# A change to a kernel

A Trainium2 kernel in Tile for eight cores. Each change is traced through the code before it is run; then its result is given, and at the end why.

## The inputs

From the reference program:

~~~python
kernel_name = 'mk_adaln_ffn_d1_seqx_r4_062ded'
~~~

The reference program's inputs, by name, type and shape, before any split over the cores:

~~~text
x: bfloat16 [64, 64, 256]
cond_8: bfloat16 [64, 8]
L0_cond_W_base: bfloat16 [256, 256]
L0_cond_b_base: bfloat16 [256]
L0_cond_As: bfloat16 [8, 16, 256]
L0_cond_Bs: bfloat16 [8, 256, 16]
L0_ffn_gate_w: bfloat16 [8, 256]
L0_ffn_w_gate: bfloat16 [8, 256, 352]
L0_ffn_w_up: bfloat16 [8, 256, 352]
L0_ffn_w_down: bfloat16 [8, 352, 256]
L0_ffn_sw_gate: bfloat16 [256, 704]
L0_ffn_sw_up: bfloat16 [256, 704]
L0_ffn_sw_down: bfloat16 [704, 256]
~~~

## The kernel

This version passes the check below.

~~~python
import concourse.bass as bass
import concourse.tile as tile
from concourse import mybir
from concourse.libnrt import (
    PhysicalAddress,
    get_dma_mask_from_physical,
    logical_to_physical_core_id,
)
from concourse.masks import make_identity
BF = mybir.dt.bfloat16
F32 = mybir.dt.float32
ACT = mybir.ActivationFunctionType
OP = mybir.AluOpType
AX = mybir.AxisListType
ET = mybir.EngineType
C = 56
NC8 = [list(range(8))]
def input_shard_spec():
    ax = ("core_a", "core_b", "hbm")
    return {"x": (ax, None, None), "cond_8": (ax, None)}
def kernel(tc, ins, outs):
    nc = tc.nc
    out = outs[0].rearrange("b s d -> (b s) d")
    x = ins["x"].rearrange("b s d -> (b s) d")
    with (
        tc.sbuf_pool(name="const", bufs=1) as cp,
        tc.sbuf_pool(name="work", bufs=3) as wp,
        tc.psum_pool(name="ps", bufs=1) as pp,
    ):
        xs = cp.tile([128, 4, 256], BF, name="xs")
        nc.sync.dma_start(out=xs[:], in_=x.rearrange("(t p) d -> p t d", p=128))
        wb = cp.tile([128, 2, 256], BF, name="wb")
        nc.scalar.dma_start(out=wb[:], in_=ins["L0_cond_W_base"].rearrange("(k p) c -> p k c", p=128))
        As = cp.tile([128, 256], BF, name="As")
        nc.sync.dma_start(out=As[:], in_=ins["L0_cond_As"].rearrange("e r c -> (e r) c"))
        Bs = cp.tile([128, 2, 8, 16], BF, name="Bs")
        for k in range(2):
            nc.scalar.dma_start(out=Bs[:, k], in_=ins["L0_cond_Bs"][:, k * 128:(k + 1) * 128, :].rearrange("e o r -> o e r"))
        cw = cp.tile([8, 8], BF, name="cw")
        nc.sync.dma_start(out=cw[:], in_=ins["cond_8"][:, :])
        gw = cp.tile([8, 256], BF, name="gw")
        nc.sync.dma_start(out=gw[:], in_=ins["L0_ffn_gate_w"][:, :])
        bb = cp.tile([128, 2], BF, name="bb")
        nc.sync.dma_start(out=bb[:], in_=ins["L0_cond_b_base"].rearrange("(k p) -> p k", p=128))
        swg = cp.tile([128, 2, 704], BF, name="swg")
        nc.sync.dma_start(out=swg[:], in_=ins["L0_ffn_sw_gate"].rearrange("(k p) f -> p k f", p=128))
        swu = cp.tile([128, 2, 704], BF, name="swu")
        nc.sync.dma_start(out=swu[:], in_=ins["L0_ffn_sw_up"].rearrange("(k p) f -> p k f", p=128))
        swd = cp.tile([128, 6, 256], BF, name="swd")
        nc.sync.dma_start(out=swd[:, 0:5], in_=ins["L0_ffn_sw_down"][0:640, :].rearrange("(k p) d -> p k d", p=128))
        nc.sync.dma_start(out=swd[0:64, 5], in_=ins["L0_ffn_sw_down"][640:704, :])
        wg = cp.tile([128, 8, 2, 384], BF, name="wg")
        wu = cp.tile([128, 8, 2, 384], BF, name="wu")
        for w in (wg, wu):
            nc.gpsimd.memset(w[:, :, :, 352:384], 0.0)
        wd = cp.tile([128, 8, 3, 256], BF, name="wd")
        for e in range(8):
            nc.sync.dma_start(out=wg[:, e, :, 0:352], in_=ins["L0_ffn_w_gate"][e].rearrange("(k p) f -> p k f", p=128))
            nc.sync.dma_start(out=wu[:, e, :, 0:352], in_=ins["L0_ffn_w_up"][e].rearrange("(k p) f -> p k f", p=128))
            nc.sync.dma_start(out=wd[:, e, 0:2], in_=ins["L0_ffn_w_down"][e, 0:256].rearrange("(k p) d -> p k d", p=128))
            nc.sync.dma_start(out=wd[0:96, e, 2], in_=ins["L0_ffn_w_down"][e, 256:352])
        ident = cp.tile([128, 128], BF, name="ident")
        make_identity(nc, ident[:])
        ut = cp.tile([128, 128], BF, name="ut")
        nc.gpsimd.memset(ut[:], 1.0)
        nc.gpsimd.affine_select(out=ut[:], in_=ut[:], compare_op=OP.is_gt, fill=0.0, base=0, pattern=[[1, 128]], channel_multiplier=-1)
        iof = cp.tile([128, C], F32, name="iof")
        nc.gpsimd.iota(iof[:], pattern=[[1, C]], base=1, channel_multiplier=0, allow_small_or_imprecise_dtypes=True)
        ioc = cp.tile([128, C], BF, name="ioc")
        nc.gpsimd.tensor_copy(ioc[:], iof[:])
        two8 = cp.tile([8, 8], BF, name="two8")
        nc.vector.tensor_scalar(out=two8[:], in0=ident[0:8, 0:8], scalar1=2.0, scalar2=None, op0=OP.mult)
        bbf = cp.tile([128, 2], F32, name="bbf")
        nc.vector.tensor_copy(bbf[:], bb[:])
        pW = pp.tile([128, 2, 256], BF, name="pW")
        for m in range(2):
            for c in range(2):
                nc.tensor.transpose(pW[:, c, m * 128:(m + 1) * 128], wb[:, m, c * 128:(c + 1) * 128], ident[:])
        WT = cp.tile([128, 2, 256], BF, name="WT")
        nc.vector.tensor_copy(WT[:], pW[:])
        pA = pp.tile([128, 4, 128], BF, name="pA")
        for c in range(2):
            nc.tensor.transpose(pA[:, c], As[:, c * 128:(c + 1) * 128], ident[:])
            nc.tensor.transpose(pA[:, 2 + c], Bs[:, c].rearrange("p e r -> p (e r)"), ident[:])
        AB = cp.tile([128, 4, 128], BF, name="AB")
        nc.vector.tensor_copy(AB[:], pA[:])
        pX = pp.tile([128, 2, 512], BF, name="pX", tag="pW")
        for t in range(4):
            for c in range(2):
                nc.tensor.transpose(pX[:, c, t * 128:(t + 1) * 128], xs[:, t, c * 128:(c + 1) * 128], ident[:])
        xT = cp.tile([128, 2, 512], BF, name="xT")
        nc.vector.tensor_copy(xT[:], pX[:])
        pG = pp.tile([128, 2, 8], BF, name="pG", tag="pA")
        for c in range(2):
            nc.tensor.transpose(pG[:, c], gw[:, c * 128:(c + 1) * 128], ident[0:8, 0:8])
        gT = cp.tile([128, 2, 8], BF, name="gT")
        nc.vector.tensor_copy(gT[:], pG[:])
        cwx = cp.tile([8, 8, 16], BF, name="cwx")
        nc.vector.tensor_copy(cwx[:], cw[:].unsqueeze(2).to_broadcast([8, 8, 16]))
        pS = pp.tile([128, 8], F32, name="pS", tag="pA")
        nc.tensor.matmul(pS[:], cwx[:].rearrange("p e r -> p (e r)"), two8[:], start=True, stop=True)
        wx = cp.tile([128, 8], F32, name="wx")
        nc.vector.tensor_copy(wx[:], pS[:])
        pH = pp.tile([128, 512], F32, name="pH", tag="pg", bufs=2)
        for c in range(2):
            nc.tensor.matmul(pH[:], AB[:, c], xT[:, c], start=(c == 0), stop=(c == 1))
        hs = cp.tile([128, 512], BF, name="hs")
        nc.vector.tensor_tensor(
            out=hs[:].rearrange("p (b s) -> p b s", b=8),
            in0=pH[:].rearrange("p (b s) -> p b s", b=8),
            in1=wx[:].unsqueeze(2).to_broadcast([128, 8, 64]),
            op=OP.mult,
        )
        xp = cp.tile([128, 2, 512], BF, name="xp")
        for m in range(2):
            pY = pp.tile([128, 512], F32, name="pY", tag="pu", bufs=2)
            for c in range(2):
                nc.tensor.matmul(pY[:], WT[:, c, m * 128:(m + 1) * 128], xT[:, c], start=(c == 0), stop=False)
            nc.tensor.matmul(pY[:], AB[:, 2 + m], hs[:], start=False, stop=True)
            nc.scalar.activation(xp[:, m], pY[:], ACT.Identity, bias=bbf[:, m:m + 1])
        pL = pp.tile([128, 4, 8], F32, name="pL", tag="pA")
        for t in range(4):
            for c in range(2):
                nc.tensor.matmul(pL[:, t], xp[:, c, t * 128:(t + 1) * 128], gT[:, c], start=(c == 0), stop=(c == 1))
        lg = cp.tile([128, 4, 8], F32, name="lg")
        nc.vector.tensor_copy(lg[:], pL[:])
        mx = cp.tile([128, 4, 8], F32, name="mx")
        ix = cp.tile([128, 4, 8], mybir.dt.uint32, name="ix")
        for t in range(4):
            nc.vector.max(mx[:, t], lg[:, t])
            nc.vector.max_index(ix[:, t], mx[:, t], lg[:, t])
        ixf = cp.tile([128, 4, 2], F32, name="ixf")
        nc.vector.tensor_copy(ixf[:], ix[:, :, 0:2])
        io8 = cp.tile([128, 8], F32, name="io8")
        nc.gpsimd.iota(io8[:], pattern=[[1, 8]], base=0, channel_multiplier=0, allow_small_or_imprecise_dtypes=True)
        m0 = cp.tile([128, 4, 8], F32, name="m0")
        m1 = cp.tile([128, 4, 8], F32, name="m1")
        for j, mm in ((0, m0), (1, m1)):
            nc.vector.tensor_tensor(
                out=mm[:], in0=io8[:].unsqueeze(1).to_broadcast([128, 4, 8]),
                in1=ixf[:, :, j:j + 1].to_broadcast([128, 4, 8]), op=OP.is_equal)
        mask = cp.tile([128, 4, 8], F32, name="mask")
        nc.vector.tensor_tensor(out=mask[:], in0=m0[:], in1=m1[:], op=OP.add)
        ls = cp.tile([128, 4, 8], F32, name="ls")
        nc.vector.tensor_tensor(out=ls[:], in0=lg[:], in1=mx[:, :, 0:1].to_broadcast([128, 4, 8]), op=OP.subtract)
        ex = cp.tile([128, 4, 8], F32, name="ex")
        nc.scalar.activation(ex[:], ls[:], ACT.Exp)
        Z = cp.tile([128, 4], F32, name="Z")
        nc.vector.tensor_reduce(out=Z[:], in_=ex[:], axis=AX.X, op=OP.add)
        nc.vector.tensor_tensor(out=ex[:], in0=ex[:], in1=mask[:], op=OP.mult)
        den = cp.tile([128, 4], F32, name="den")
        nc.vector.tensor_reduce(out=den[:], in_=ex[:], axis=AX.X, op=OP.add)
        nc.vector.scalar_tensor_tensor(out=den[:], in0=Z[:], scalar=1e-20, in1=den[:], op0=OP.mult, op1=OP.add)
        nc.vector.reciprocal(den[:], den[:])
        comb = cp.tile([128, 4, 8], F32, name="comb")
        nc.vector.scalar_tensor_tensor(out=comb[:], in0=ex[:], scalar=2.5, in1=den[:].unsqueeze(2).to_broadcast([128, 4, 8]), op0=OP.mult, op1=OP.mult)
        maskb = cp.tile([128, 32], BF, name="maskb")
        nc.vector.tensor_copy(maskb[:], mask[:].rearrange("p t e -> p (t e)"))
        pP = pp.tile([128, 32], F32, name="pP", tag="pA")
        nc.tensor.matmul(pP[:], ut[:], maskb[:], start=True, stop=True)
        q = cp.tile([128, 4, 8], F32, name="q")
        nc.vector.scalar_tensor_tensor(out=q[:].rearrange("p t e -> p (t e)"), in0=pP[:], scalar=1.0, in1=mask[:].rearrange("p t e -> p (t e)"), op0=OP.add, op1=OP.mult)
        pT = pp.tile([128, 4, 256], BF, name="pT", tag="pW")
        for t in range(4):
            for c in range(2):
                nc.tensor.transpose(pT[:, t, c * 128:(c + 1) * 128], xp[:, c, t * 128:(t + 1) * 128], ident[:])
        xk = cp.tile([128, 4, 256], BF, name="xk")
        nc.scalar.copy(xk[:], pT[:])
        acc = cp.tile([128, 4, 256], F32, name="acc")
        fin = cp.tile([128, 4, 256], BF, name="fin")
        gs = []
        for j in range(6):
            lo, hi = j * 128, min(704, (j + 1) * 128)
            m = hi - lo
            pg = pp.tile([128, 512], F32, name="pg", tag="pg", bufs=2)
            pu = pp.tile([128, 512], F32, name="pu", tag="pu", bufs=2)
            for c in range(2):
                nc.tensor.matmul(pg[:m], swg[:, c, lo:hi], xp[:, c], start=(c == 0), stop=(c == 1))
            for c in range(2):
                nc.tensor.matmul(pu[:m], swu[:, c, lo:hi], xp[:, c], start=(c == 0), stop=(c == 1))
            sg = wp.tile([128, 512], BF, name="sg", tag="sg")
            nc.scalar.activation(sg[:m], pg[:m], ACT.Silu)
            gg = wp.tile([128, 512], BF, name="gg", tag="gg", bufs=6)
            nc.vector.tensor_tensor(out=gg[:m], in0=pu[:m], in1=sg[:m], op=OP.mult)
            gs.append((gg, m))
        for h in range(2):
            po = pp.tile([128, 2, 256], F32, name="po", tag="po", bufs=2)
            for tt in range(2):
                t = h * 2 + tt
                for j, (gg, m) in enumerate(gs):
                    nc.tensor.matmul(po[:, tt], gg[:m, t * 128:(t + 1) * 128], swd[:m, j], start=(j == 0), stop=(j == len(gs) - 1))
            nc.vector.tensor_tensor(out=acc[:, 2 * h:2 * h + 2], in0=po[:], in1=xs[:, 2 * h:2 * h + 2], op=OP.add)
        S = [cp.tile([128, 8, C], BF, name=f"S{t}") for t in range(4)]
        Sw = [cp.tile([128, 8, 64], BF, name=f"Sw{t}") for t in range(4)]
        for t in range(4):
            nc.gpsimd.memset(Sw[t][:], 0.0)
        for t in range(4):
            nc.vector.tensor_tensor(out=S[t][:], in0=ioc[:].unsqueeze(1).to_broadcast([128, 8, C]),
                                    in1=q[:, t].unsqueeze(2).to_broadcast([128, 8, C]), op=OP.is_equal)
            nc.gpsimd.tensor_tensor(out=Sw[t][:, :, 0:C], in0=S[t][:], in1=comb[:, t].unsqueeze(2).to_broadcast([128, 8, C]), op=OP.mult)
        xg = [cp.tile([128, 2, 8, 2, C], BF, name=f"xg{g}") for g in range(2)]
        for t in range(4):
            for c in range(2):
                pX2 = pp.tile([128, 8, C], F32, name="pX2", tag="pA" if c else "pW")
                nc.tensor.matmul(pX2[:].rearrange("p e c -> p (e c)"), xk[:, t, c * 128:(c + 1) * 128], S[t][:].rearrange("p e c -> p (e c)"), start=True, stop=True)
                dst = xg[t // 2][:, c, :, t % 2, :]
                if c:
                    nc.vector.tensor_copy(dst, pX2[:])
                else:
                    nc.scalar.copy(dst, pX2[:])
        ggb = [cp.tile([128, 3, 2, 64], BF, name=f"ggb{i}") for i in range(4)]
        for i in range(4):
            nc.gpsimd.memset(ggb[i][:], 0.0)
        recv = cp.tile([128, 4, 8, 256], BF, name="recv")
        with tc.collective(replica_groups=NC8, shared_outs=[recv[:]], sems=4) as cc:
            for g in range(2):
                Y = cp.tile([128, 8, 256], BF, name=f"Y{g}")
                ST = cp.tile([128, 8, 128], BF, name=f"ST{g}")
                for e in range(8):
                    pg = pp.tile([128, 3, 2 * C], F32, name="pg", tag="pg", bufs=2)
                    pu = pp.tile([128, 3, 2 * C], F32, name="pu", tag="pu", bufs=2)
                    for w, p in ((wg, pg), (wu, pu)):
                        for j in range(3):
                            for c in range(2):
                                nc.tensor.matmul(p[:, j], w[:, e, c, j * 128:(j + 1) * 128], xg[g][:, c, e].rearrange("p t c -> p (t c)"), start=(c == 0), stop=(c == 1))
                    sg = wp.tile([128, 3, 2 * C], BF, name="sgr", tag="sgr")
                    nc.scalar.activation(sg[:], pg[:], ACT.Silu)
                    gg = ggb[e % 4]
                    nc.vector.tensor_tensor(out=gg[:, :, :, 0:C], in0=pu[:].rearrange("p j (t c) -> p j t c", t=2), in1=sg[:].rearrange("p j (t c) -> p j t c", t=2), op=OP.mult)
                    po = pp.tile([128, 256], F32, name="poy", tag="po", bufs=2)
                    for j in range(3):
                        m = 128 if j < 2 else 96
                        nc.tensor.matmul(po[:], gg[:m, j].rearrange("p t c -> p (t c)"), wd[:m, e, j], start=(j == 0), stop=(j == 2))
                    if e % 2:
                        nc.vector.tensor_copy(Y[:, e], po[:])
                    else:
                        nc.scalar.copy(Y[:, e], po[:])
                for tt in range(2):
                    t = 2 * g + tt
                    pT2 = pp.tile([128, 4, 128], BF, name="pT2", tag="pA" if tt else "pW")
                    for i in range(4):
                        nc.tensor.transpose(pT2[:, i], Sw[t][:, 2 * i:2 * i + 2].rearrange("p e c -> p (e c)"), ident[:])
                    for h in range(2):
                        eng = nc.vector.tensor_copy if h else nc.scalar.copy
                        eng(ST[tt * 64:(tt + 1) * 64, h::2, :], pT2[h * 64:(h + 1) * 64])
                pC = [pp.tile([128, 256], F32, name=f"pC{tt}", tag="pA" if tt else "pW") for tt in range(2)]
                for e in range(8):
                    for tt in range(2):
                        r = slice(tt * 64, (tt + 1) * 64)
                        nc.tensor.matmul(pC[tt][:], ST[r, e], Y[r, e], start=(e == 0), stop=(e == 7))
                for tt in range(2):
                    t = 2 * g + tt
                    nc.vector.tensor_tensor(out=fin[:, t], in0=pC[tt][:], in1=acc[:, t], op=OP.add)
                    for arm in tc.SwitchCoreId([ET.Pool], n=512):
                        rank = arm.logical % 8
                        root = logical_to_physical_core_id((arm.logical - rank) % 128, arm.node_id_4 & 1, trn_type="TRN2")
                        pa = PhysicalAddress.from_phys(root)
                        mask_ = get_dma_mask_from_physical(arm.pa.phys, root)
                        eng = [i for i in range(16) if mask_ >> i & 1][:8]
                        cc.remote_dma(recv[:, t, rank], fin[:, t], remote_sem=cc.sems[t],
                                      pid=pa.pnc, routing_id=pa.rid, dma_engine_mask=sum(1 << i for i in eng))
                        if rank == 0:
                            cc.wait_inc(cc.sems[t], 64, acquire=[recv[:, t]])
                    for arm in tc.SwitchCoreId([ET.SP], n=512):
                        if arm.logical % 8 == 0:
                            nc.sync.dma_start(out=out.rearrange("(r t p) d -> t p r d", r=8, p=128)[t], in_=recv[:, t])
~~~

## The check

Each version is built for the chip and then run in the instruction-level simulator with its race detector on. The run must end, and the outputs must be finite and agree with the reference within bounds. A version can fail by a data race, a semaphore race, a deadlock, NaN or inf, wrong values, a read of memory that it has not written, or a refusal by the build. The simulator fills memory that was never written with NaN and refuses most reads of bytes that still belong to an earlier tile. Tile gives a tile its slot at its first write; tiles of one tag take their slots in the order in which the code first writes them, while other ready work may be reordered; a deadlock over slots is found when the kernel is built.

## Change 1, to the kernel above

~~~diff
--- before.py
+++ after.py
@@ -6,7 +6,6 @@
     get_dma_mask_from_physical,
     logical_to_physical_core_id,
 )
-from concourse.masks import make_identity
 BF = mybir.dt.bfloat16
 F32 = mybir.dt.float32
 ACT = mybir.ActivationFunctionType
@@ -14,6 +13,7 @@
 AX = mybir.AxisListType
 ET = mybir.EngineType
 C = 56
+EULER = 2.718281828459045
 NC8 = [list(range(8))]
 def input_shard_spec():
     ax = ("core_a", "core_b", "hbm")
@@ -26,6 +26,7 @@
         tc.sbuf_pool(name="const", bufs=1) as cp,
         tc.sbuf_pool(name="work", bufs=3) as wp,
         tc.psum_pool(name="ps", bufs=1) as pp,
+        tc.manual_schedule(engines={ET.PE}),
     ):
         xs = cp.tile([128, 4, 256], BF, name="xs")
         nc.sync.dma_start(out=xs[:], in_=x.rearrange("(t p) d -> p t d", p=128))
@@ -46,21 +47,26 @@
         nc.sync.dma_start(out=swg[:], in_=ins["L0_ffn_sw_gate"].rearrange("(k p) f -> p k f", p=128))
         swu = cp.tile([128, 2, 704], BF, name="swu")
         nc.sync.dma_start(out=swu[:], in_=ins["L0_ffn_sw_up"].rearrange("(k p) f -> p k f", p=128))
-        swd = cp.tile([128, 6, 256], BF, name="swd")
-        nc.sync.dma_start(out=swd[:, 0:5], in_=ins["L0_ffn_sw_down"][0:640, :].rearrange("(k p) d -> p k d", p=128))
-        nc.sync.dma_start(out=swd[0:64, 5], in_=ins["L0_ffn_sw_down"][640:704, :])
         wg = cp.tile([128, 8, 2, 384], BF, name="wg")
         wu = cp.tile([128, 8, 2, 384], BF, name="wu")
-        for w in (wg, wu):
-            nc.gpsimd.memset(w[:, :, :, 352:384], 0.0)
         wd = cp.tile([128, 8, 3, 256], BF, name="wd")
+        swd = cp.tile([128, 6, 256], BF, name="swd")
         for e in range(8):
             nc.sync.dma_start(out=wg[:, e, :, 0:352], in_=ins["L0_ffn_w_gate"][e].rearrange("(k p) f -> p k f", p=128))
             nc.sync.dma_start(out=wu[:, e, :, 0:352], in_=ins["L0_ffn_w_up"][e].rearrange("(k p) f -> p k f", p=128))
             nc.sync.dma_start(out=wd[:, e, 0:2], in_=ins["L0_ffn_w_down"][e, 0:256].rearrange("(k p) d -> p k d", p=128))
             nc.sync.dma_start(out=wd[0:96, e, 2], in_=ins["L0_ffn_w_down"][e, 256:352])
+        nc.sync.dma_start(out=swd[:, 0:5], in_=ins["L0_ffn_sw_down"][0:640, :].rearrange("(k p) d -> p k d", p=128))
+        nc.sync.dma_start(out=swd[0:64, 5], in_=ins["L0_ffn_sw_down"][640:704, :])
+        warm = cp.tile([128, 512], BF, name="warm")
+        nc.vector.memset(warm[:], 0.0)
         ident = cp.tile([128, 128], BF, name="ident")
-        make_identity(nc, ident[:])
+        nc.gpsimd.memset(ident[:], 1.0)
+        nc.gpsimd.affine_select(out=ident[:], in_=ident[:], compare_op=OP.is_equal, fill=0.0, base=0, pattern=[[1, 128]], channel_multiplier=-1)
+        two8 = cp.tile([8, 8], BF, name="two8")
+        nc.gpsimd.tensor_scalar(out=two8[:], in0=ident[0:8, 0:8], scalar1=2.0, scalar2=None, op0=OP.mult)
+        io8 = cp.tile([128, 8], F32, name="io8")
+        nc.gpsimd.iota(io8[:], pattern=[[1, 8]], base=0, channel_multiplier=0, allow_small_or_imprecise_dtypes=True)
         ut = cp.tile([128, 128], BF, name="ut")
         nc.gpsimd.memset(ut[:], 1.0)
         nc.gpsimd.affine_select(out=ut[:], in_=ut[:], compare_op=OP.is_gt, fill=0.0, base=0, pattern=[[1, 128]], channel_multiplier=-1)
@@ -68,42 +74,59 @@
         nc.gpsimd.iota(iof[:], pattern=[[1, C]], base=1, channel_multiplier=0, allow_small_or_imprecise_dtypes=True)
         ioc = cp.tile([128, C], BF, name="ioc")
         nc.gpsimd.tensor_copy(ioc[:], iof[:])
-        two8 = cp.tile([8, 8], BF, name="two8")
-        nc.vector.tensor_scalar(out=two8[:], in0=ident[0:8, 0:8], scalar1=2.0, scalar2=None, op0=OP.mult)
         bbf = cp.tile([128, 2], F32, name="bbf")
-        nc.vector.tensor_copy(bbf[:], bb[:])
-        pW = pp.tile([128, 2, 256], BF, name="pW")
+        nc.gpsimd.tensor_copy(bbf[:], bb[:])
+        cwx = cp.tile([8, 8, 16], BF, name="cwx")
+        nc.gpsimd.tensor_copy(cwx[:], cw[:].unsqueeze(2).to_broadcast([8, 8, 16]))
+        ee = cp.tile([128, 32], F32, name="ee")
+        nc.gpsimd.memset(ee[:], EULER)
+        for w in (wg, wu):
+            nc.gpsimd.memset(w[:, :, :, 352:384], 0.0)
+        ggb = [cp.tile([128, 3, 2, 64], BF, name=f"ggb{i}") for i in range(4)]
+        for i in range(4):
+            nc.gpsimd.memset(ggb[i][:], 0.0)
+        Sw = [cp.tile([128, 8, 64], BF, name=f"Sw{t}") for t in range(4)]
+        for t in range(4):
+            nc.gpsimd.memset(Sw[t][:], 0.0)
+        res = cp.tile([128, 4, 256], F32, name="res")
+        nc.gpsimd.tensor_copy(res[:], xs[:])
+        pK = pp.tile([128, 512], F32, name="pK", tag="po", bufs=2)
+        def spin(n):
+            for _ in range(n):
+                nc.tensor.matmul(pK[:], warm[:, 0:128], warm[:], start=True, stop=True)
+        spin(5)
+        xT = cp.tile([128, 2, 512], BF, name="xT")
+        for c in range(2):
+            pX = pp.tile([128, 512], BF, name="pX", tag="pg", bufs=2)
+            for t in range(4):
+                nc.tensor.transpose(pX[:, t * 128:(t + 1) * 128], xs[:, t, c * 128:(c + 1) * 128], ident[:])
+            if c:
+                nc.scalar.copy(xT[:, c], pX[:])
+            else:
+                nc.vector.tensor_copy(xT[:, c], pX[:])
+        pW = pp.tile([128, 2, 256], BF, name="pW", tag="pW")
         for m in range(2):
             for c in range(2):
                 nc.tensor.transpose(pW[:, c, m * 128:(m + 1) * 128], wb[:, m, c * 128:(c + 1) * 128], ident[:])
         WT = cp.tile([128, 2, 256], BF, name="WT")
-        nc.vector.tensor_copy(WT[:], pW[:])
-        pA = pp.tile([128, 4, 128], BF, name="pA")
+        nc.scalar.copy(WT[:], pW[:])
+        pA = pp.tile([128, 2, 128], BF, name="pA", tag="pA")
         for c in range(2):
             nc.tensor.transpose(pA[:, c], As[:, c * 128:(c + 1) * 128], ident[:])
-            nc.tensor.transpose(pA[:, 2 + c], Bs[:, c].rearrange("p e r -> p (e r)"), ident[:])
-        AB = cp.tile([128, 4, 128], BF, name="AB")
-        nc.vector.tensor_copy(AB[:], pA[:])
-        pX = pp.tile([128, 2, 512], BF, name="pX", tag="pW")
-        for t in range(4):
-            for c in range(2):
-                nc.tensor.transpose(pX[:, c, t * 128:(t + 1) * 128], xs[:, t, c * 128:(c + 1) * 128], ident[:])
-        xT = cp.tile([128, 2, 512], BF, name="xT")
-        nc.vector.tensor_copy(xT[:], pX[:])
-        pG = pp.tile([128, 2, 8], BF, name="pG", tag="pA")
-        for c in range(2):
-            nc.tensor.transpose(pG[:, c], gw[:, c * 128:(c + 1) * 128], ident[0:8, 0:8])
-        gT = cp.tile([128, 2, 8], BF, name="gT")
-        nc.vector.tensor_copy(gT[:], pG[:])
-        cwx = cp.tile([8, 8, 16], BF, name="cwx")
-        nc.vector.tensor_copy(cwx[:], cw[:].unsqueeze(2).to_broadcast([8, 8, 16]))
-        pS = pp.tile([128, 8], F32, name="pS", tag="pA")
+        AT = cp.tile([128, 2, 128], BF, name="AT")
+        nc.vector.tensor_copy(AT[:], pA[:])
+        pB = pp.tile([128, 2, 128], BF, name="pB", tag="pu", bufs=2)
+        for c in range(2):
+            nc.tensor.transpose(pB[:, c], Bs[:, c].rearrange("p e r -> p (e r)"), ident[:])
+        BT = cp.tile([128, 2, 128], BF, name="BT")
+        nc.vector.tensor_copy(BT[:], pB[:])
+        pS = pp.tile([128, 8], F32, name="pS", tag="pu", bufs=2)
         nc.tensor.matmul(pS[:], cwx[:].rearrange("p e r -> p (e r)"), two8[:], start=True, stop=True)
         wx = cp.tile([128, 8], F32, name="wx")
         nc.vector.tensor_copy(wx[:], pS[:])
         pH = pp.tile([128, 512], F32, name="pH", tag="pg", bufs=2)
         for c in range(2):
-            nc.tensor.matmul(pH[:], AB[:, c], xT[:, c], start=(c == 0), stop=(c == 1))
+            nc.tensor.matmul(pH[:], AT[:, c], xT[:, c], start=(c == 0), stop=(c == 1))
         hs = cp.tile([128, 512], BF, name="hs")
         nc.vector.tensor_tensor(
             out=hs[:].rearrange("p (b s) -> p b s", b=8),
@@ -112,12 +135,21 @@
             op=OP.mult,
         )
         xp = cp.tile([128, 2, 512], BF, name="xp")
+        pY = [pp.tile([128, 512], F32, name=f"pY{m}", tag="pu", bufs=2) for m in range(2)]
         for m in range(2):
-            pY = pp.tile([128, 512], F32, name="pY", tag="pu", bufs=2)
-            for c in range(2):
-                nc.tensor.matmul(pY[:], WT[:, c, m * 128:(m + 1) * 128], xT[:, c], start=(c == 0), stop=False)
-            nc.tensor.matmul(pY[:], AB[:, 2 + m], hs[:], start=False, stop=True)
-            nc.scalar.activation(xp[:, m], pY[:], ACT.Identity, bias=bbf[:, m:m + 1])
+            for c in range(2):
+                nc.tensor.matmul(pY[m][:], WT[:, c, m * 128:(m + 1) * 128], xT[:, c], start=(c == 0), stop=False)
+        pG = pp.tile([128, 2, 8], BF, name="pG", tag="pA")
+        for c in range(2):
+            nc.tensor.transpose(pG[:, c], gw[:, c * 128:(c + 1) * 128], ident[0:8, 0:8])
+        gT = cp.tile([128, 2, 8], BF, name="gT")
+        nc.scalar.copy(gT[:], pG[:])
+        for m in range(2):
+            nc.tensor.matmul(pY[m][:], BT[:, m], hs[:], start=False, stop=True)
+            if m:
+                nc.vector.tensor_scalar(out=xp[:, m], in0=pY[m][:], scalar1=bbf[:, m:m + 1], scalar2=None, op0=OP.add)
+            else:
+                nc.scalar.activation(xp[:, m], pY[m][:], ACT.Identity, bias=bbf[:, m:m + 1])
         pL = pp.tile([128, 4, 8], F32, name="pL", tag="pA")
         for t in range(4):
             for c in range(2):
@@ -128,48 +160,46 @@
         ix = cp.tile([128, 4, 8], mybir.dt.uint32, name="ix")
         for t in range(4):
             nc.vector.max(mx[:, t], lg[:, t])
+        for t in range(4):
             nc.vector.max_index(ix[:, t], mx[:, t], lg[:, t])
         ixf = cp.tile([128, 4, 2], F32, name="ixf")
         nc.vector.tensor_copy(ixf[:], ix[:, :, 0:2])
-        io8 = cp.tile([128, 8], F32, name="io8")
-        nc.gpsimd.iota(io8[:], pattern=[[1, 8]], base=0, channel_multiplier=0, allow_small_or_imprecise_dtypes=True)
-        m0 = cp.tile([128, 4, 8], F32, name="m0")
-        m1 = cp.tile([128, 4, 8], F32, name="m1")
-        for j, mm in ((0, m0), (1, m1)):
+        mk2 = cp.tile([128, 2, 4, 8], F32, name="mk2")
+        for j in range(2):
             nc.vector.tensor_tensor(
-                out=mm[:], in0=io8[:].unsqueeze(1).to_broadcast([128, 4, 8]),
+                out=mk2[:, j], in0=io8[:].unsqueeze(1).to_broadcast([128, 4, 8]),
                 in1=ixf[:, :, j:j + 1].to_broadcast([128, 4, 8]), op=OP.is_equal)
-        mask = cp.tile([128, 4, 8], F32, name="mask")
-        nc.vector.tensor_tensor(out=mask[:], in0=m0[:], in1=m1[:], op=OP.add)
-        ls = cp.tile([128, 4, 8], F32, name="ls")
-        nc.vector.tensor_tensor(out=ls[:], in0=lg[:], in1=mx[:, :, 0:1].to_broadcast([128, 4, 8]), op=OP.subtract)
-        ex = cp.tile([128, 4, 8], F32, name="ex")
-        nc.scalar.activation(ex[:], ls[:], ACT.Exp)
-        Z = cp.tile([128, 4], F32, name="Z")
-        nc.vector.tensor_reduce(out=Z[:], in_=ex[:], axis=AX.X, op=OP.add)
-        nc.vector.tensor_tensor(out=ex[:], in0=ex[:], in1=mask[:], op=OP.mult)
-        den = cp.tile([128, 4], F32, name="den")
-        nc.vector.tensor_reduce(out=den[:], in_=ex[:], axis=AX.X, op=OP.add)
-        nc.vector.scalar_tensor_tensor(out=den[:], in0=Z[:], scalar=1e-20, in1=den[:], op0=OP.mult, op1=OP.add)
-        nc.vector.reciprocal(den[:], den[:])
+        mask = cp.tile([128, 32], BF, name="mask")
+        nc.vector.tensor_tensor(out=mask[:], in0=mk2[:, 0].rearrange("p t e -> p (t e)"), in1=mk2[:, 1].rearrange("p t e -> p (t e)"), op=OP.add)
+        q = cp.tile([128, 4, 8], F32, name="q")
+        def slots():
+            pP = pp.tile([128, 32], F32, name="pP", tag="pA")
+            nc.tensor.matmul(pP[:], ut[:], mask[:], start=True, stop=True)
+            nc.vector.scalar_tensor_tensor(out=q[:].rearrange("p t e -> p (t e)"), in0=pP[:], scalar=1.0, in1=mask[:], op0=OP.add, op1=OP.mult)
         comb = cp.tile([128, 4, 8], F32, name="comb")
-        nc.vector.scalar_tensor_tensor(out=comb[:], in0=ex[:], scalar=2.5, in1=den[:].unsqueeze(2).to_broadcast([128, 4, 8]), op0=OP.mult, op1=OP.mult)
-        maskb = cp.tile([128, 32], BF, name="maskb")
-        nc.vector.tensor_copy(maskb[:], mask[:].rearrange("p t e -> p (t e)"))
-        pP = pp.tile([128, 32], F32, name="pP", tag="pA")
-        nc.tensor.matmul(pP[:], ut[:], maskb[:], start=True, stop=True)
-        q = cp.tile([128, 4, 8], F32, name="q")
-        nc.vector.scalar_tensor_tensor(out=q[:].rearrange("p t e -> p (t e)"), in0=pP[:], scalar=1.0, in1=mask[:].rearrange("p t e -> p (t e)"), op0=OP.add, op1=OP.mult)
-        pT = pp.tile([128, 4, 256], BF, name="pT", tag="pW")
-        for t in range(4):
-            for c in range(2):
-                nc.tensor.transpose(pT[:, t, c * 128:(c + 1) * 128], xp[:, c, t * 128:(t + 1) * 128], ident[:])
+        def weights():
+            ls = cp.tile([128, 4, 8], F32, name="ls")
+            nc.gpsimd.tensor_tensor(out=ls[:], in0=lg[:], in1=mx[:, :, 0:1].to_broadcast([128, 4, 8]), op=OP.subtract)
+            ex = cp.tile([128, 4, 8], F32, name="ex")
+            nc.gpsimd.tensor_tensor(out=ex[:].rearrange("p t e -> p (t e)"), in0=ee[:], in1=ls[:].rearrange("p t e -> p (t e)"), op=OP.pow)
+            Z = cp.tile([128, 4], F32, name="Z")
+            nc.vector.tensor_reduce(out=Z[:], in_=ex[:], axis=AX.X, op=OP.add)
+            em = cp.tile([128, 4, 8], F32, name="em")
+            nc.gpsimd.tensor_tensor(out=em[:].rearrange("p t e -> p (t e)"), in0=ex[:].rearrange("p t e -> p (t e)"), in1=mask[:], op=OP.mult)
+            den = cp.tile([128, 4], F32, name="den")
+            nc.vector.tensor_reduce(out=den[:], in_=em[:], axis=AX.X, op=OP.add)
+            nc.vector.scalar_tensor_tensor(out=den[:], in0=Z[:], scalar=1e-20, in1=den[:], op0=OP.mult, op1=OP.add)
+            nc.vector.reciprocal(den[:], den[:])
+            nc.vector.scalar_tensor_tensor(out=comb[:], in0=em[:], scalar=2.5, in1=den[:].unsqueeze(2).to_broadcast([128, 4, 8]), op0=OP.mult, op1=OP.mult)
         xk = cp.tile([128, 4, 256], BF, name="xk")
-        nc.scalar.copy(xk[:], pT[:])
-        acc = cp.tile([128, 4, 256], F32, name="acc")
-        fin = cp.tile([128, 4, 256], BF, name="fin")
-        gs = []
-        for j in range(6):
+        def tokmajor():
+            pT = pp.tile([128, 4, 256], BF, name="pT", tag="pW")
+            for t in range(4):
+                for c in range(2):
+                    nc.tensor.transpose(pT[:, t, c * 128:(c + 1) * 128], xp[:, c, t * 128:(t + 1) * 128], ident[:])
+            nc.scalar.copy(xk[:], pT[:])
+        sh = []
+        def shared_glu(j):
             lo, hi = j * 128, min(704, (j + 1) * 128)
             m = hi - lo
             pg = pp.tile([128, 512], F32, name="pg", tag="pg", bufs=2)
@@ -180,26 +210,17 @@
                 nc.tensor.matmul(pu[:m], swu[:, c, lo:hi], xp[:, c], start=(c == 0), stop=(c == 1))
             sg = wp.tile([128, 512], BF, name="sg", tag="sg")
             nc.scalar.activation(sg[:m], pg[:m], ACT.Silu)
-            gg = wp.tile([128, 512], BF, name="gg", tag="gg", bufs=6)
+            gg = cp.tile([128, 512], BF, name=f"gs{j}")
             nc.vector.tensor_tensor(out=gg[:m], in0=pu[:m], in1=sg[:m], op=OP.mult)
-            gs.append((gg, m))
-        for h in range(2):
-            po = pp.tile([128, 2, 256], F32, name="po", tag="po", bufs=2)
-            for tt in range(2):
-                t = h * 2 + tt
-                for j, (gg, m) in enumerate(gs):
-                    nc.tensor.matmul(po[:, tt], gg[:m, t * 128:(t + 1) * 128], swd[:m, j], start=(j == 0), stop=(j == len(gs) - 1))
-            nc.vector.tensor_tensor(out=acc[:, 2 * h:2 * h + 2], in0=po[:], in1=xs[:, 2 * h:2 * h + 2], op=OP.add)
+            sh.append((gg, m))
         S = [cp.tile([128, 8, C], BF, name=f"S{t}") for t in range(4)]
-        Sw = [cp.tile([128, 8, 64], BF, name=f"Sw{t}") for t in range(4)]
-        for t in range(4):
-            nc.gpsimd.memset(Sw[t][:], 0.0)
-        for t in range(4):
+        xg = [cp.tile([128, 2, 8, 2, C], BF, name=f"xg{g}") for g in range(2)]
+        def select(t):
             nc.vector.tensor_tensor(out=S[t][:], in0=ioc[:].unsqueeze(1).to_broadcast([128, 8, C]),
                                     in1=q[:, t].unsqueeze(2).to_broadcast([128, 8, C]), op=OP.is_equal)
+        def weigh(t):
             nc.gpsimd.tensor_tensor(out=Sw[t][:, :, 0:C], in0=S[t][:], in1=comb[:, t].unsqueeze(2).to_broadcast([128, 8, C]), op=OP.mult)
-        xg = [cp.tile([128, 2, 8, 2, C], BF, name=f"xg{g}") for g in range(2)]
-        for t in range(4):
+        def gather(t):
             for c in range(2):
                 pX2 = pp.tile([128, 8, C], F32, name="pX2", tag="pA" if c else "pW")
                 nc.tensor.matmul(pX2[:].rearrange("p e c -> p (e c)"), xk[:, t, c * 128:(c + 1) * 128], S[t][:].rearrange("p e c -> p (e c)"), start=True, stop=True)
@@ -208,59 +229,124 @@
                     nc.vector.tensor_copy(dst, pX2[:])
                 else:
                     nc.scalar.copy(dst, pX2[:])
-        ggb = [cp.tile([128, 3, 2, 64], BF, name=f"ggb{i}") for i in range(4)]
-        for i in range(4):
-            nc.gpsimd.memset(ggb[i][:], 0.0)
-        recv = cp.tile([128, 4, 8, 256], BF, name="recv")
-        with tc.collective(replica_groups=NC8, shared_outs=[recv[:]], sems=4) as cc:
-            for g in range(2):
-                Y = cp.tile([128, 8, 256], BF, name=f"Y{g}")
-                ST = cp.tile([128, 8, 128], BF, name=f"ST{g}")
-                for e in range(8):
-                    pg = pp.tile([128, 3, 2 * C], F32, name="pg", tag="pg", bufs=2)
-                    pu = pp.tile([128, 3, 2 * C], F32, name="pu", tag="pu", bufs=2)
-                    for w, p in ((wg, pg), (wu, pu)):
-                        for j in range(3):
-                            for c in range(2):
-                                nc.tensor.matmul(p[:, j], w[:, e, c, j * 128:(j + 1) * 128], xg[g][:, c, e].rearrange("p t c -> p (t c)"), start=(c == 0), stop=(c == 1))
-                    sg = wp.tile([128, 3, 2 * C], BF, name="sgr", tag="sgr")
-                    nc.scalar.activation(sg[:], pg[:], ACT.Silu)
-                    gg = ggb[e % 4]
-                    nc.vector.tensor_tensor(out=gg[:, :, :, 0:C], in0=pu[:].rearrange("p j (t c) -> p j t c", t=2), in1=sg[:].rearrange("p j (t c) -> p j t c", t=2), op=OP.mult)
-                    po = pp.tile([128, 256], F32, name="poy", tag="po", bufs=2)
-                    for j in range(3):
-                        m = 128 if j < 2 else 96
-                        nc.tensor.matmul(po[:], gg[:m, j].rearrange("p t c -> p (t c)"), wd[:m, e, j], start=(j == 0), stop=(j == 2))
-                    if e % 2:
-                        nc.vector.tensor_copy(Y[:, e], po[:])
-                    else:
-                        nc.scalar.copy(Y[:, e], po[:])
+        Y = [cp.tile([128, 8, 256], BF, name=f"Y{g}") for g in range(2)]
+        ST = [cp.tile([128, 8, 128], BF, name=f"ST{g}") for g in range(2)]
+        live = {}
+        def glu(g, e):
+            pg = pp.tile([128, 3, 2 * C], F32, name="pg", tag="pg", bufs=2)
+            pu = pp.tile([128, 3, 2 * C], F32, name="pu", tag="pu", bufs=2)
+            for w, p in ((wg, pg), (wu, pu)):
+                for j in range(3):
+                    for c in range(2):
+                        nc.tensor.matmul(p[:, j], w[:, e, c, j * 128:(j + 1) * 128], xg[g][:, c, e].rearrange("p t c -> p (t c)"), start=(c == 0), stop=(c == 1))
+            sg = wp.tile([128, 3, 2 * C], BF, name="sgr", tag="sgr")
+            nc.scalar.activation(sg[:], pg[:], ACT.Silu)
+            gg = ggb[e % 4]
+            nc.vector.tensor_tensor(out=gg[:, :, :, 0:C], in0=pu[:].rearrange("p j (t c) -> p j t c", t=2), in1=sg[:].rearrange("p j (t c) -> p j t c", t=2), op=OP.mult)
+            live[g, e] = gg
+        def down(g, e):
+            gg = live.pop((g, e))
+            po = pp.tile([128, 256], F32, name="poy", tag="po", bufs=2)
+            for j in range(3):
+                m = 128 if j < 2 else 96
+                nc.tensor.matmul(po[:], gg[:m, j].rearrange("p t c -> p (t c)"), wd[:m, e, j], start=(j == 0), stop=(j == 2))
+            if e % 2:
+                nc.vector.tensor_copy(Y[g][:, e], po[:])
+            else:
+                nc.scalar.copy(Y[g][:, e], po[:])
+        def scatter_t(t):
+            g, tt = t // 2, t % 2
+            pT2 = pp.tile([128, 4, 128], BF, name="pT2", tag="pA" if tt else "pW")
+            for i in range(4):
+                nc.tensor.transpose(pT2[:, i], Sw[t][:, 2 * i:2 * i + 2].rearrange("p e c -> p (e c)"), ident[:])
+            for h in range(2):
+                eng = nc.vector.tensor_copy if h else nc.scalar.copy
+                eng(ST[g][tt * 64:(tt + 1) * 64, h::2, :], pT2[h * 64:(h + 1) * 64])
+        pC = {}
+        def shared_down(g):
+            for tt in range(2):
+                t = 2 * g + tt
+                pC[t] = pp.tile([128, 256], F32, name=f"pC{tt}", tag="pA" if tt else "pW")
+                for j, (gg, m) in enumerate(sh):
+                    nc.tensor.matmul(pC[t][:], gg[:m, t * 128:(t + 1) * 128], swd[:m, j], start=(j == 0), stop=False)
+        def combine(g, es):
+            for e in es:
                 for tt in range(2):
-                    t = 2 * g + tt
-                    pT2 = pp.tile([128, 4, 128], BF, name="pT2", tag="pA" if tt else "pW")
-                    for i in range(4):
-                        nc.tensor.transpose(pT2[:, i], Sw[t][:, 2 * i:2 * i + 2].rearrange("p e c -> p (e c)"), ident[:])
-                    for h in range(2):
-                        eng = nc.vector.tensor_copy if h else nc.scalar.copy
-                        eng(ST[tt * 64:(tt + 1) * 64, h::2, :], pT2[h * 64:(h + 1) * 64])
-                pC = [pp.tile([128, 256], F32, name=f"pC{tt}", tag="pA" if tt else "pW") for tt in range(2)]
-                for e in range(8):
-                    for tt in range(2):
-                        r = slice(tt * 64, (tt + 1) * 64)
-                        nc.tensor.matmul(pC[tt][:], ST[r, e], Y[r, e], start=(e == 0), stop=(e == 7))
-                for tt in range(2):
-                    t = 2 * g + tt
-                    nc.vector.tensor_tensor(out=fin[:, t], in0=pC[tt][:], in1=acc[:, t], op=OP.add)
-                    for arm in tc.SwitchCoreId([ET.Pool], n=512):
-                        rank = arm.logical % 8
-                        root = logical_to_physical_core_id((arm.logical - rank) % 128, arm.node_id_4 & 1, trn_type="TRN2")
-                        pa = PhysicalAddress.from_phys(root)
-                        mask_ = get_dma_mask_from_physical(arm.pa.phys, root)
-                        eng = [i for i in range(16) if mask_ >> i & 1][:8]
-                        cc.remote_dma(recv[:, t, rank], fin[:, t], remote_sem=cc.sems[t],
-                                      pid=pa.pnc, routing_id=pa.rid, dma_engine_mask=sum(1 << i for i in eng))
-                        if rank == 0:
-                            cc.wait_inc(cc.sems[t], 64, acquire=[recv[:, t]])
-                    for arm in tc.SwitchCoreId([ET.SP], n=512):
-                        if arm.logical % 8 == 0:
-                            nc.sync.dma_start(out=out.rearrange("(r t p) d -> t p r d", r=8, p=128)[t], in_=recv[:, t])
+                    r = slice(tt * 64, (tt + 1) * 64)
+                    nc.tensor.matmul(pC[2 * g + tt][:], ST[g][r, e], Y[g][r, e], start=False, stop=(e == 7))
+        fin = [cp.tile([128, 256], BF, name=f"fin{t}") for t in range(4)]
+        recv = [cp.tile([128, 8, 256], BF, name=f"recv{t}") for t in range(4)]
+        n_eng = 8
+        def finish(g, cc):
+            for tt in range(2):
+                t = 2 * g + tt
+                nc.vector.tensor_tensor(out=fin[t][:], in0=pC[t][:], in1=res[:, t], op=OP.add)
+            for arm in tc.SwitchCoreId([ET.Pool], n=512):
+                rank = arm.logical % 8
+                root = logical_to_physical_core_id((arm.logical - rank) % 128, arm.node_id_4 & 1, trn_type="TRN2")
+                pa = PhysicalAddress.from_phys(root)
+                reach = get_dma_mask_from_physical(arm.pa.phys, root)
+                eng = [i for i in range(16) if reach >> i & 1][:n_eng]
+                for t in (2 * g, 2 * g + 1):
+                    cc.remote_dma(recv[t][:, rank], fin[t][:], remote_sem=cc.sems[t], local_sem=cc.sems[4],
+                                  pid=pa.pnc, routing_id=pa.rid, dma_engine_mask=sum(1 << i for i in eng))
+                    if rank == 0:
+                        cc.wait_inc(cc.sems[t], 8 * n_eng, acquire=[recv[t][:]])
+                if g:
+                    cc.wait_inc(cc.sems[4], 4 * n_eng, acquire_for_writing=[f[:] for f in fin], block_collective=True)
+            for arm in tc.SwitchCoreId([ET.SP], n=512):
+                if arm.logical % 8 == 0:
+                    for t in (2 * g, 2 * g + 1):
+                        nc.sync.dma_start(out=out.rearrange("(r t p) d -> t p r d", r=8, p=128)[t], in_=recv[t][:])
+        with tc.collective(replica_groups=NC8, shared_outs=[r[:] for r in recv], sems=5) as cc:
+            shared_glu(0)
+            shared_glu(1)
+            tokmajor()
+            shared_glu(2)
+            shared_glu(3)
+            slots()
+            select(0)
+            select(1)
+            weights()
+            shared_glu(4)
+            gather(0)
+            shared_glu(5)
+            gather(1)
+            select(2)
+            select(3)
+            for t in range(4):
+                weigh(t)
+            glu(0, 0)
+            glu(0, 1)
+            down(0, 0)
+            glu(0, 2)
+            down(0, 1)
+            gather(2)
+            glu(0, 3)
+            down(0, 2)
+            gather(3)
+            glu(0, 4)
+            down(0, 3)
+            scatter_t(0)
+            glu(0, 5)
+            down(0, 4)
+            scatter_t(1)
+            glu(0, 6)
+            down(0, 5)
+            glu(0, 7)
+            down(0, 6)
+            scatter_t(2)
+            scatter_t(3)
+            glu(1, 0)
+            down(0, 7)
+            shared_down(0)
+            combine(0, range(8))
+            finish(0, cc)
+            for e in range(1, 8):
+                glu(1, e)
+                down(1, e - 1)
+            shared_down(1)
+            down(1, 7)
+            combine(1, range(7))
+            combine(1, [7])
+            finish(1, cc)
~~~

### Trace

1. The diff, in order.
- Imports and `EULER`: `make_identity` goes; a constant arrives.
- `tc.manual_schedule(engines={ET.PE})`: TensorE keeps written order.
- Loads: `swd` is issued after the expert weights. `warm`, `ee` and `res` are new, and `ident`, `two8`, `io8`, `bbf` and `cwx` are made on GpSimd.
- PSUM: `pK` takes tag po; `pX` pg; `pB`, `pS`, `pY0`, `pY1` pu; `pA`, `pG`, `pL`, `pP` pA; `pW`, `pT` pW.
- Router: `mk2`, bf16 `mask`, and GpSimd `pow` in place of Exp.
- Shared expert: `gs{j}` in `cp`; its down product accumulates into `pC`.
- Experts are pipelined as `glu`/`down`, with gathers interleaved.
- Collective: five semaphores, `local_sem`, separate `fin{t}` and `recv{t}`, and the body moved inside.

2. Banks: pW 1, pA 1, pg 2, pu 2, po 2, which is 8. The largest tiles are [128,512] F32 and `pT` [128,4,256] BF, each 2048 bytes, so each fits one bank.

3. Can TensorE's fixed order cycle over slots?
- pu runs `pB`, `pS`, `pY0`, `pY1`. `pY0` needs the `BT` copy and `pY1` the `wx` copy; both depend only on earlier matmuls.
- pg runs `pX`, `pX`, `pH`: `pH` needs the first `xT` copy, which it reads anyway.
- pA runs `pA`, `pG`, `pL`, `pP`, the gathers, `pT2`, `pC1`, `pC3`. `pG` waits for `AT`; `pP` waits for `lg`, on which its mask depends too.
- pW runs `pW`, `pT`, the gathers, `pT2` for t=0 and 2, `pC0`, `pC2`. `scatter_t(2)` precedes `shared_down(0)`, and `finish(0)` reads `pC` before `shared_down(1)` writes.
- po starts with `pK`, which has no reader; its release hangs on its own matmuls.
No slot waits on a later TensorE instruction.

4. First reads.
- `warm` is wholly memset before `spin(5)`.
- `ident` is filled with 1 and then selected where column minus partition is 0, giving the diagonal.
- `two8` and `cwx` read written 8-partition areas.
- `ggb` and `Sw` are zeroed whole, so columns 56 to 63 are defined.
- `wd[:m, e, j]` stops at 96 for j=2. `swd[:m, j]` stops at 64 for j=5, as does `gs5`. Padding columns of `wg` and `wu` are memset before `glu`.
Every byte read has an earlier writer.

5. Is each moved operation legal? GpSimd reads `lg`, `mx`, `ee`, `ls`, `ex`, `mask`, `ident`, `ut`, `iof`, `S`, `comb`, `xs`, `bb` and `cw`, all SBUF. Each PSUM reader is VectorE or ScalarE, with at most one PSUM input. The bias add takes PSUM `pY[1]` and pointer `bbf` in F32. The sum giving `mask` is elementwise, with values 0 or 1 exact in bf16. The Trainium skill does not say whether GpSimd has `pow`; the arithmetic is sound, as base 2.718 is positive and `ls` is at most 0, so results lie in (0,1].

6. Router values: `ex` stays unmasked for `Z`, while `em` holds the masked values for `den` and `comb`. That is the old formula with separate storage. `select` still compares `ioc` (1 to 56) with `q`, which is rank plus 1 or zero. `slots()` precedes `select(0)` and `weights()` precedes every `weigh`.

7. Pipeline, by hand. `glu(0,0)` writes ggb0, `glu(0,1)` ggb1, `down(0,0)` reads ggb0, `glu(0,2)` writes ggb2. Middle: `down(0,3)` reads ggb3 after `glu(0,4)` rewrites ggb0, already read by `down(0,0)`. At the seam, `glu(1,0)` writes ggb0 while `down(0,7)` still needs ggb3. Last: `glu(1,7)`, `down(1,6)`, `shared_down(1)`, `down(1,7)`. `glu(1,0)` needs `xg[1]`, filled by gathers 2 and 3 earlier. `live` returns the right buffer each time.

8. Accumulation: `shared_down` opens each `pC[t]` with start at j=0 over 128 output partitions, then adds j=1 to 5 with stop false. `combine` adds e=0 to 7, with start false. Only one group is open per bank. Group 1 runs `range(7)` and then 7, so all eight experts are counted. `finish` adds `res`, the F32 copy of `xs`; the shared sum is already in `pC`, so nothing is added twice.

9. Row tiles in one bank: `shared_down(0)` ends with `gg[:64]` against `swd[:64, 5]` into `pC[1]`, row tile 0 to 63. `combine` then writes `pC[0]` from rows 0 to 63, and `pC[1]` from rows 64 to 127. Can the first and third overlap in one bank? The Trainium skill's PSUM page says different row tiles must not access one bank at the same time. Tile supplies only queue order here.
- The middle matmul, e=0 tt=0, uses rows 0 to 63, as the first one does. It must follow the first's 256 columns through those rows.
- The skill's TensorE page states that matmuls start and end in program order. The third therefore cannot start before the middle one has started, by which time the first has streamed out.
- For `pC[3]`, `down(1,7)` lies between, with 128-row matmuls.
The access is narrow: order comes from one intervening matmul on the shared rows. A detector that counts row tiles as independent could still object.

10. Semaphores. Each of 8 ranks sends `recv[t]` on 8 engines, so `sems[t]` reaches 64, equal to `8 * n_eng`. `sems[4]` gains 8 per local send, four sends giving 32, equal to `4 * n_eng`, waited once after all four are issued. No partial value is waited for. That wait covers all `fin` tiles; each has one writer only.

11. Could rank 0's Pool wait hang? It sends t=0, waits for 64, then sends t=1. Other ranks send without waiting for rank 0's sends. All `weigh` calls feed `scatter_t`, which TensorE issues before `combine(0)`, so no needed Pool work sits behind the wait. Each output store on SP reads `recv[t]` after its acquire.

12. Forecast: slot order, values, first reads and semaphore totals close. The riskiest access is the 64-row `swd[:m, j]` product in `pC[1]`, followed by a rows 64 to 127 product. It is closed by `for tt in range(2):` placing a rows 0 to 63 matmul between, with residual doubt over a stricter detector. A pass is the likelier result.

Verdict before the run: it passes the check (chance of passing: 62 in 100).

### Result

The version failed with a data race.

~~~text
concourse.bass_interp.WorkerRaceCondition: Worker process crashed during simulation: 1 (exit code 1), 2 (exit code 1), 3 (exit code 1), 4 (exit code 1), 5 (exit code 1), 6 (exit code 1), 7 (exit code 1), 8 (exit code 1)
Worker 1 raised bass_rust.PsumBankConflict: PSUM bank conflict (core 0): PE WRITE(pC1_663) and the earlier PE WRITE(pC1_663) both use PSUM bank 5, partitions 0-31, and nothing orders them: the earlier instruction is PE instruction #482 and engine PE is only synchronized with PE instructions through #428. PSUM collision: two Tensor Engine matmuls from different row tiles (stationary operands at SBUF partitions 0 and 64, tiling mode 64x128) write the same PSUM bank quadrant (partitions 0-127 and 0-127) without ordering. The PE array runs different row tiles of one tiling mode concurrently; on tr [cut]
Prior Instruction I-669 :  PE Matmult out=[dt.float32@pC1_663_set:[[256, 128], [1, 256]]] in=[dt.bfloat16@swd_127_set+1280:[[1536, 64], [1, 256]], dt.bfloat16@gs5_409_set+128:[[512, 64], [1, 128]]] start_tensor_calc=False stop_tensor_calc=False tile_size=(64, 128) tile_position=(0, 0) ldweights=False  layer=timed_kernel
Current Instruction I-671 :  PE Matmult out=[dt.float32@pC1_663_set:[[256, 128], [1, 256]]] in=[dt.bfloat16@Y0_302_set+131072:[[2048, 64], [1, 256]], dt.bfloat16@ST0_304_set+65536:[[1024, 64], [1, 128]]] start_tensor_calc=False stop_tensor_calc=False tile_size=(64, 128) tile_position=(64, 0) ldweights=False  layer=timed_kernel
Prior Instruction Traceback:
File "kernel.py", line 342, in kernel
shared_down(0)
File "kernel.py", line 271, in shared_down
nc.tensor.matmul(pC[t][:], gg[:m, t * 128:(t + 1) * 128], swd[:m, j], start=(j == 0), stop=False)
~~~

## Trying a fix

Step 9 found the pair: I-669, rows 0 to 63 of `gs5` and `swd`, then I-671, rows 64 to 127, both in `pC1`, bank 5; the report is cut. Its intervening matmul is no accepted ordering. Zero rows make the j=5 product 128 rows deep in both groups, so `pC3` is mended too.

~~~diff
--- before.py
+++ after.py
@@ -59,4 +59,5 @@
         nc.sync.dma_start(out=swd[:, 0:5], in_=ins["L0_ffn_sw_down"][0:640, :].rearrange("(k p) d -> p k d", p=128))
         nc.sync.dma_start(out=swd[0:64, 5], in_=ins["L0_ffn_sw_down"][640:704, :])
+        nc.vector.memset(swd[64:128, 5], 0.0)
         warm = cp.tile([128, 512], BF, name="warm")
         nc.vector.memset(warm[:], 0.0)
@@ -212,6 +213,8 @@
             nc.scalar.activation(sg[:m], pg[:m], ACT.Silu)
             gg = cp.tile([128, 512], BF, name=f"gs{j}")
+            if m < 128:
+                nc.vector.memset(gg[m:128, :], 0.0)
             nc.vector.tensor_tensor(out=gg[:m], in0=pu[:m], in1=sg[:m], op=OP.mult)
-            sh.append((gg, m))
+            sh.append((gg, 128))
         S = [cp.tile([128, 8, C], BF, name=f"S{t}") for t in range(4)]
         xg = [cp.tile([128, 2, 8, 2, C], BF, name=f"xg{g}") for g in range(2)]
~~~

The shared products now all use 128 rows, so `pC1` and `pC3` receive 64-row writes only from rows 64 to 127. Both added operands are zero, hence no NaN and no changed sum, and no new space is used. The remaining risks are a detector that also objects to a 128-row write before a 64-row one, which the report's words about one tiling mode make unlikely, and a collective fault hidden behind this stop. Chance of passing: 82 in 100.

The patched version passed the check.

The run confirms the cause and the patch as a whole; the patched version was not run on a chip. The patch cures the fault: the j=5 products now span rows 0 to 127, so no write from rows 0 to 63 alone reaches `pC1` or `pC3`. It gives up no part of the change, at the price of two zero fills. No run tested either fill or the `pC3` pair alone.

## Why change 1 failed

The deciding rule is in the message and on the Trainium skill's PSUM page: row tiles of one tiling mode may not write one bank quadrant concurrently, and software must order them. Before the change `po` held the shared product and each `pC[tt]` took one row tile only.

Harm on a chip is unclear: that page reports error 1004 for such writes when they collide, and the failing run here was in the simulator.

The trace in hindsight. Step 9 found the exact pair and closed it wrongly: "by which time the first has streamed out". The start of the tt=0 matmul was taken as the end of the first product's writes to the bank. The Trainium skill's TensorE page lets the drain of one matmul overlap the next one's fill, so streaming in is not having written. No line here synchronises the row tiles. The `64` rows of j=5 beside `r = slice(tt * 64, (tt + 1) * 64)` showed it before the run.

Step 9 also closed `pC[3]` on the 128-row matmuls of `down(1,7)`. That is unproven: the failing run stopped at `pC1`, and the patched version removes this pair too.

Step 11 is false in part: `cc.wait_inc` for `sems[t]` executes nothing, so rank 0's Pool does not stop before sending t=1. Later accesses to `recv[t]` wait. Step 12 repeats step 9's false closure of `pC1` and weighed the doubt too lightly.

To carry over. When accumulations are merged into one PSUM bank, list the SBUF start partition and row count of every matmul that writes it. Two row tiles of one tiling mode that write one bank quadrant need real synchronisation, and an intervening 64-row matmul on TensorE's queue did not count as such.
